# A change to a kernel

A Trainium2 kernel in raw Bass. Each change is traced through the code before it is run; then its result is given, and at the end why.

## The inputs

The reference program's inputs, by name, type and shape:

~~~text
x: float32 [6250, 128]
src: int32 [100000]
dst: int32 [100000]
L0_gnn_W: float32 [128, 128]
L0_gnn_att_src: float32 [8, 16]
L0_gnn_att_dst: float32 [8, 16]
L0_gnn_bias: float32 [128]
L0_gnn_bn_gamma: float32 [128]
L0_gnn_bn_beta: float32 [128]
L1_gnn_W: float32 [128, 128]
L1_gnn_b: float32 [128]
L1_gnn_gamma: float32 [128]
L1_gnn_beta: float32 [128]
L2_gnn_W_pre: float32 [256, 128]
L2_gnn_b_pre: float32 [128]
L2_gnn_W_post: float32 [1664, 128]
L2_gnn_b_post: float32 [128]
L2_gnn_W_lin: float32 [128, 128]
L2_gnn_b_lin: float32 [128]
L2_gnn_gamma: float32 [128]
L2_gnn_beta: float32 [128]
L3_gnn_W_l: float32 [128, 128]
L3_gnn_b_l: float32 [128]
L3_gnn_W_r: float32 [128, 128]
L3_gnn_b_r: float32 [128]
L3_gnn_att: float32 [128]
L3_gnn_bias: float32 [128]
~~~

## The kernel

This version passes the check below. Parts that the changes do not touch are left out, as marked.

~~~python
import concourse.bass as bass
from concourse import mybir
from contextlib import ExitStack
import math
F32, I32, BF16 = mybir.dt.float32, mybir.dt.int32, mybir.dt.bfloat16
ALU, ACT, AX = mybir.AluOpType, mybir.ActivationFunctionType, mybir.AxisListType
P = 128
D = 128
N = 6250
E = 100000
TILES = -(-N // P)
LAST = N - (TILES - 1) * P
CHUNKS = -(-E // P)
FULL = E // P
TAIL = E - FULL * P
GROUP = 8
GROUPS = -(-(CHUNKS + TILES - 1) // GROUP)
STEPS = GROUPS * GROUP
IT = -(-(STEPS + GROUP) // P)
SPAD = IT * P
SLOTS = GROUP * P
BIG = 1e38
HEADS, HF = 8, 16
# ... lines 24 to 31 left out
TG = 7
# ... lines 33 to 35 left out
    def sb(name, shape, dt):
        g[name] = ctx.enter_context(nc.sbuf_tensor(name, shape, dt))
# ... lines 38 to 41 left out
    sb("iota_col", [P, 1], F32)
    sb("ones", [P, P], F32)
    sb("mhalf", [P, P], F32)
    sb("loc", [P, SPAD], F32)
    sb("loc_end", [P, SPAD], F32)
# ... lines 47 to 66 left out
def wait(eng, sem, value):
    if isinstance(value, int) and value <= 0:
        return
    eng.wait_ge(sem, value)
def wait_alone(eng, sem, value, stood):
    if isinstance(value, int) and value <= 0:
        return
    eng.wait_ge(sem, value)
    if not isinstance(value, int):
        eng.sem_inc(stood, 1)
# ... lines 77 to 95 left out
def load_tiles(nc, engine, row, lo, n, top=TILES - 1):
# ... lines 97 to 102 left out
        self.nc, self.ctx, self.prefix, self.all = nc, ctx, prefix, []
# ... lines 104 to 114 left out
        def sb(name, shape, dt):
            return ctx.enter_context(nc.sbuf_tensor(name, shape, dt))
        sem = Semaphores(nc, ctx, "")
# ... lines 118 to 126 left out
        before = sb("before", [P, IT, SPAD], BF16)
# ... lines 128 to 249 left out
                def then(ins):
                    step(ins)
                    dve.wait_ge(v_done, n[0])
# ... lines 253 to 279 left out
                V.tensor_copy(g["iota_col"][:], intp[:, 0:1]).then_inc(consts, 1)
# ... lines 281 to 334 left out
                    V.tensor_scalar(g["loc_end"][:, cols], ps_t[:, 1, 0:P], -1.0, None, ALU.add)
# ... lines 336 to 376 left out
def norm_matmul(nc, g, name, H, W, NC, evacuate, loads=(), stores=(), column=None):
# ... lines 378 to 380 left out
    with ExitStack() as ctx:
        sem = Semaphores(nc, ctx, name)
        SQ = ctx.enter_context(nc.sbuf_tensor(name + "_sq", [P, 2, TG, D], F32))
# ... lines 384 to 406 left out
        with nc.Block() as block:
# ... lines 408 to 461 left out
            def _(dve):
# ... lines 463 to 465 left out
                for j in range(NG + 3):
# ... lines 467 to 472 left out
                    if 0 <= i < NG:
                        dve.wait_ge(squared, i + 1)
                        V.tensor_reduce(var[:, tiles(i)], SQ[:, i % 2], AX.X, ALU.add).then_inc(var_done, 1)
# ... lines 476 to 494 left out
def node_matmul(nc, g, name, SRC, W, NC, evacuate, loads=()):
    per = 512 // NC
    banks = [(u, min(per, TG - u)) for u in range(0, TG, per)]
    with ExitStack() as ctx:
        sem = Semaphores(nc, ctx, name)
# ... lines 500 to 505 left out
        stood = sem("_stood")
# ... lines 507 to 514 left out
        with nc.Block() as block:
# ... lines 516 to 520 left out
            def _(pool):
                def body(i):
                    wait_alone(pool, turned, i, stood)
                    pool.tensor_copy(STG[:], SRC[:, bass.ds(i * TG, TG), :]).then_inc(staged, 1)
                groups(pool, body)
            @block.tensor
            def _(pe):
                if loads:
                    pe.wait_ge(loaded, 16 * len(loads))
                def body(i):
# ... lines 531 to 534 left out
                    wait(pe, taken, i)
# ... lines 536 to 542 left out
            def _(act):
                def body(i):
                    wait_alone(act, turned, i + 1, stood)
                    nc.scalar.copy(HT[:, 0:4, :], TP[:, 0, :].rearrange("p (u n) -> p u n", n=P))
                    nc.scalar.copy(HT[:, 4:TG, :], TP[:, 1, 0:(TG - 4) * P].rearrange("p (u n) -> p u n", n=P)).then_inc(ht_in, 1)
                groups(act, body)
            @block.vector
            def _(dve):
                if loads:
                    dve.wait_ge(loaded, 16 * len(loads))
                def body(i):
                    wait(dve, taken, i)
# ... lines 555 to 562 left out
def batch_norm(nc, g, name, U, H, gamma, beta):
    with ExitStack() as ctx:
        sem = Semaphores(nc, ctx, name)
        SQ = ctx.enter_context(nc.sbuf_tensor(name + "_sq", [P, TILES, D], F32))
# ... lines 567 to 579 left out
        stood = sem("_stood")
        with nc.Block() as block:
# ... lines 582 to 594 left out
                        nc.tensor.matmul(out, g["ones"][:], A[:, bass.ds(t, 1), :].rearrange("p o d -> p (o d)"), start=start, stop=False)
# ... lines 596 to 608 left out
                    nc.tensor.matmul(out, g["ones"][0:LAST, :], A[0:LAST, TILES - 1, :],
                                     start=False, stop=True).then_inc(summed, 1)
# ... lines 611 to 613 left out
            def _(act):
                def square(i):
                    wait_alone(act, centred, i + 1, stood)
                    nc.scalar.activation(SQ[:, bass.ds(i * TG, TG), :], U[:, bass.ds(i * TG, TG), :], ACT.Square).then_inc(squared, 1)
# ... lines 618 to 620 left out
            def _(dve):
                V = nc.vector
                n = [0]
                def then(ins):
                    n[0] += 1
                    ins.then_inc(stat, 1)
                    dve.wait_ge(stat, n[0])
                dve.wait_ge(summed, 1)
                then(V.tensor_scalar(mean[:], PM[:, 0:D], 1.0 / N, None, ALU.mult))
                with dve.Fori(0, NG) as i:
                    group = U[:, bass.ds(i * TG, TG), :]
                    V.tensor_tensor(group, group, per_feature(mean[:], TG), ALU.subtract).then_inc(centred, 1)
# ... lines 633 to 646 left out
        self.eng, self.sem, self.n = eng, sem, before
    def then(self, ins):
        ins.then_inc(self.sem, 1)
        self.n = self.n + 1
        self.eng.wait_ge(self.sem, self.n)
def gather_step(g, pool, table, out, step, gathered):
    pool.indirect_dma_start(out=out, out_offset=None, in_=table,
                            in_offset=bass.IndirectOffsetOnAxis(ap=g["src_idx"][:, step:step + 1], axis=0)).then_inc(gathered, 16)
def onehot_rows(nodes, loc, k):
    return (nodes[:].unsqueeze(1).to_broadcast([P, GROUP, P]),
            loc[:, bass.ds(k * GROUP, GROUP)].unsqueeze(2).to_broadcast([P, GROUP, P]))
class SoftmaxParts:
    def __init__(self, nc, g, ctx, name, heads, ACC, scaled, onehot_type=F32):
        self.nc, self.g, self.heads, self.ACC = nc, g, heads, ACC
        self.scaled = scaled
        self.changes = GROUP + len(scaled)
        def sb(n, shape, dt=F32):
            return ctx.enter_context(nc.sbuf_tensor(name + n, shape, dt))
        self.sem = sem = Semaphores(nc, ctx, name)
        self.LR = sb("LR", [P, 2, SLOTS], BF16)
        self.MS = sb("MS", [heads, 2, SLOTS], BF16)
# ... lines 668 to 674 stand in the diff
        self.fac = sb("fac", [heads, 1])
        self.OH = sb("OH", [heads, P])
        self.LOC = sb("LOC", [P, 4, GROUP])
        self.DG = sb("DG", [heads, heads + 1])
        self.rest = sb("rest", [P, 1])
        self.R = sb("R", [P, heads])
        self.ET = ctx.enter_context(nc.psum_tensor(name + "ET", [heads, SLOTS], F32))
        self.SB = ctx.enter_context(nc.psum_tensor(name + "SB", [P, 512], F32))
        self.OUT = ctx.enter_context(nc.psum_tensor(name + "OUT", [P, 3, 512], F32))
        self.RP = self.SB[:, 256:256 + heads + 1]
        self.gathered = g["gathered"]
        self.base = g["rows_gathered"][:]
        self.locrow_in = [sem(f"locrow_in{b}") for b in range(2)]
        self.masks_in = [sem(f"masks_in{b}") for b in range(2)]
# ... lines 689 to 696 stand in the diff
        self.scores, self.scores_done = self.ET, self.et_done
        self.r_done = sem("r_done")
        self.p_done = sem("p_done")
        self.mm_done = sem("mm_done")
        self.acc_done = sem("acc_done")
        self.maxima_step = sem("maxima_step")
        self.factor_step = sem("factor_step")
        self.loc_in = sem("loc_in")
    def gathers(self, pool, table, G, rows, used, per=1):
        for k in range(GROUPS):
            b = k % 4
            wait(pool, used, per * (k - 3))
            for s in range(GROUP):
                gather_step(self.g, pool, table[:, :], G[:, b, s, 0:rows], k * GROUP + s, self.gathered[b])
    def rows_in(self, sp):
        def locrow(k, c):
            sp.dma_start(self.LR[:, c, :], self.g["row_loc"][bass.ds(k * SLOTS, SLOTS)].partition_broadcast(P)).then_inc(self.locrow_in[c], 16)
# ... lines 714 to 719 stand in the diff
                sp.dma_start(t[:, c, :], self.g[row][bass.ds(k * SLOTS, SLOTS)].partition_broadcast(self.heads)).then_inc(self.masks_in[c], 16)
        in_groups_of_four(sp, body)
# ... lines 722 to 754 stand in the diff
        self.nc.scalar.copy(self.LOC[:, b, :], self.g["loc"][:, bass.ds(k * GROUP, GROUP)]).then_inc(self.loc_in, 1)
    def factor(self, act, k):
        wait_alone(act, self.drop_done, k + 1, self.stood)
        self.nc.scalar.activation(self.fac[:], self.drop[:], ACT.Exp).then_inc(self.fac_done, 1)
    def factor_diagonal(self, dve, k):
        dve.wait_ge(self.fac_done, k + 1)
        h = self.heads
# ... lines 762 to 765 left out
    def read_factors(self, dve, k):
        V, h = self.nc.vector, self.heads
# ... lines 768 to 781 left out
    def additions(self, dve, k, tiles, between):
        V, ACC, R, h = self.nc.vector, self.ACC, self.R, self.heads
# ... lines 784 to 795 left out
        AC = ACC.shape[2]
        for s, t in enumerate(tiles):
            dst = ACC[:, bass.ds(t, 1), :].rearrange("p o c -> p (o c)")
            dve.wait_ge(self.acc_done, done + len(self.scaled) + s)
            V.tensor_tensor(dst, dst, self.OUT[:, s // 3, (s % 3) * AC:(s % 3 + 1) * AC], ALU.add).then_inc(self.acc_done, 1)
            for work in between[s * len(between) // GROUP:(s + 1) * len(between) // GROUP]:
                work()
    def results_read(self, pe, k, last=GROUP - 1):
        wait(pe, self.acc_done, self.changes * k + 1 - (GROUP - 1 - last) if not is_first(k) else 0)
    def close(self, dve):
        dve.wait_ge(self.acc_done, self.changes * GROUPS + 1)
    def finish(self):
        self.sem.clear()
        for b in range(4):
            self.g["rows_gathered"][b] += 16 * GROUP * (GROUPS // 4)
def gat_pass(nc, g, table, destination, ACC):
    heads, hd, AC = HEADS, HF, ACC.shape[2]
    WC = D + heads
    with ExitStack() as ctx:
        def sb(n, shape, dt=F32):
            return ctx.enter_context(nc.sbuf_tensor("e0_" + n, shape, dt))
        parts = SoftmaxParts(nc, g, ctx, "e0_", heads, ACC, (slice(0, D), slice(D, WC)), BF16)
        sem = parts.sem
        G = sb("G", [P, 4, GROUP, WC])
        S = sb("S", [P, 2, GROUP, P])
        APART = sb("APART", [P, GROUP, P])
        Z = sb("Z", [P, GROUP, heads])
        exact = sb("exact", [P, TILES, heads])
        split = sb("split", [P, TILES, 3, heads], BF16)
# ... lines 825 to 831 stand in the diff
        dp_done = sem("dp_done")
# ... lines 833 to 839 stand in the diff
        rh_done = sem("rh_done")
        with nc.Block() as block:
            @block.gpsimd
            def _(pool):
                parts.gathers(pool, table, G, WC, rh_done, 4)
            @block.sync
            def _(sp):
                parts.rows_in(sp)
            @block.scalar
# ... lines 849 to 855 stand in the diff
                    wait_alone(act, s_done, k, parts.stood)
                    for s in range(GROUP):
                        ins = nc.scalar.activation(APART[:, s, :], g["iota_row"][:], ACT.Square,
                                                   bias=parts.LOC[:, b, s:s + 1], scale=-1.0)
                    ins.then_inc(apart_done, 1)
                    wait_alone(act, apart_done, k + 1, parts.stood)
                    wait_alone(act, parts.mm_done, k - 1, parts.stood)
                    nc.scalar.activation(S[:, b % 2], APART[:], ACT.Relu, bias=g["ones"][:, 0:1], scale=-1.0).then_inc(s_done, 1)
                def body(k, i, b):
# ... lines 865 to 871 stand in the diff
            def _(dve):
                V = nc.vector
                c = Count(dve, split_done, 0)
                c.then(V.tensor_copy(split[:, :, 0, :], destination))
                c.then(V.tensor_tensor(exact[:], destination, split[:, :, 0, :], ALU.subtract))
                c.then(V.tensor_copy(split[:, :, 1, :], exact[:]))
# ... lines 878 to 899 stand in the diff
                        dve.wait_ge(parts.gathered[b], parts.base[b] + 16 * GROUP * (i + 1))
                        dve.wait_ge(dp_done, k + 1)
                    else:
                        dve.wait_ge(summed, 3 * k + part)
                    V.tensor_tensor(Z[:], Z[:] if part else G[:, b, :, D:D + heads], dp_view[:, :, part, :],
                                    ALU.add).then_inc(summed, 1)
                def scores(k, b):
                    dve.wait_ge(summed, 3 * k + 3)
                    V.scalar_tensor_tensor(SC[:, b % 2], Z[:], SLOPE, Z[:], ALU.mult, ALU.max).then_inc(score, 1)
                def previous(k, b, between=()):
                    before = None if is_first(k) else k - 1
                    tiles = parts.tiles_of(dve, before)
                    differences(k, b)
                    parts.factor_diagonal(dve, k)
                    parts.accumulate(dve, before, tiles,
                                     [lambda part=part: weighted_rows(k, b, part) for part in range(4)] + list(between))
                    parts.read_factors(dve, k)
                def body(k, i, b):
                    between = []
                    if not is_last(k):
                        nxt = (k + 1, i + (b + 1) // 4, (b + 1) % 4)
                        between += [lambda part=part: score_sums(*nxt, part) for part in range(3)]
                        between.append(lambda: scores(k + 1, b + 1))
                    if is_first(k):
                        for work in between:
                            work()
                    else:
# ... lines 927 to 933 stand in the diff
                in_groups_of_four(dve, body)
                previous(GROUPS - 1, 3)
                parts.accumulate(dve, GROUPS - 1, parts.tiles_of(dve, GROUPS - 1))
                parts.close(dve)
            @block.tensor
            def _(pe):
                def destinations(k, b, tiles):
                    pe.wait_ge(parts.st_done, k + 1)
                    for s, t in enumerate(tiles):
                        ins = nc.tensor.matmul(dp_view[:, s], parts.ST[:, b % 2, s * P:(s + 1) * P],
                                               split[:, bass.ds(t, 1)].rearrange("p o c h -> p (o c h)"), start=True, stop=True)
                    ins.then_inc(dp_done, 1)
                def tiles_of(k):
                    return load_tiles(nc, mybir.EngineType.PE, g["tile_row"], k * GROUP, GROUP)
                def sums(k, b):
                    pe.wait_ge(s_done, k + 1)
                    for s in range(GROUP):
                        if s % 3 == 0:
                            last = min(s + 2, GROUP - 1)
                            pe.wait_ge(rh_done, 4 * k + last // 2 + 1)
                            parts.results_read(pe, k, last)
                        ins = nc.tensor.matmul(parts.OUT[:, s // 3, (s % 3) * AC:(s % 3 + 1) * AC], S[:, b % 2, s, :],
# ... lines 956 to 962 stand in the diff
                        tiles = tiles_of(k + 1)
                    pe.wait_ge(score, k + 1)
                    for s in range(GROUP):
                        ins = nc.tensor.transpose(parts.ET[:, s * P:(s + 1) * P], SC[:, b % 2, s, :], g["eye"][:])
                    ins.then_inc(parts.et_done, 1)
                    if not is_last(k):
                        destinations(k + 1, b + 1, tiles)
                    if not is_first(k):
                        parts.factor_of_nodes(pe, k - 1)
                        sums(k - 1, b + 3)
                    wait_alone(pe, parts.cm_done, k + 1, parts.stood)
                    for s in range(GROUP):
                        ins = nc.tensor.transpose(stab[:, s, :], parts.CM[:, s * P:(s + 1) * P], g["eye"][0:heads, 0:heads])
# ... lines 976 to 980 left out
def gatv2_pass(nc, g, table, minus_xr, ACC, att):
    AC = D + 1
    HALF = GROUP // 2
    with ExitStack() as ctx:
        def sb(n, shape, dt=F32):
            return ctx.enter_context(nc.sbuf_tensor("v_" + n, shape, dt))
        sem = Semaphores(nc, ctx, "v_")
        G = sb("G", [P, 4, GROUP, AC + 1])
        XR = sb("XR", [P, TILES, 3, D], BF16)
        LR = sb("LR", [P, 2, SLOTS], BF16)
        ST = sb("ST", [P, 2, SLOTS], BF16)
        MS = sb("MS", [GROUP, 2, P], BF16)
        ME = sb("ME", [GROUP, 2, P], BF16)
# ... lines 994 to 996 left out
        S = sb("S", [P, 2, GROUP, P])
        RH = sb("RH", [P, GROUP, AC])
        PW = sb("PW", [P, GROUP])
        R = sb("R", [P, 2, GROUP])
# ... lines 1001 to 1007 left out
        CM = sb("CM", [GROUP, P])
        DIF = sb("DIF", [GROUP, P])
        PR = sb("PR", [GROUP, P])
        drop = sb("drop", [GROUP, 1])
# ... lines 1012 to 1016 left out
        ROWS = ctx.enter_context(nc.psum_tensor("v_ROWS", [P, 512], F32))
        nodes, weights = NODES[:, 0:P], NX[:, 0:GROUP]
        scores, factors = ROWS[0:GROUP, 0:P], ROWS[:, P:P + GROUP]
        last_row, before = ROWS[0:1, 160:160 + GROUP], ROWS[0:GROUP, 192:193]
        gathered = g["gathered"]
        base = g["rows_gathered"][:]
        locrow_in = [sem(f"locrow_in{c}") for c in range(2)]
# ... lines 1024 to 1027 left out
        stood = sem("stood")
        st_done = sem("st_done")
# ... lines 1030 to 1040 left out
        cm_done = sem("cm_done")
# ... lines 1042 to 1057 left out
        with nc.Block() as block:
            @block.gpsimd
            def _(pool):
                pool.memset(G[:, :, :, 0:1], 1.0).then_inc(start, 1)
                for k in range(GROUPS):
                    b = k % 4
                    wait(pool, rh_done, GROUP * (k - 3))
# ... lines 1065 to 1067 left out
            def _(sp):
# ... lines 1069 to 1072 left out
                def body(k, i, b):
                    c = b % 2
                    wait(sp, st_done, k - 1)
                    sp.dma_start(LR[:, c, :], g["row_loc"][bass.ds(k * SLOTS, SLOTS)].partition_broadcast(P)).then_inc(locrow_in[c], 16)
                    wait(sp, drop_done, k - 1)
                    for t, row in ((MS, "row_start"), (ME, "row_end"), (MF, "row_first")):
                        sp.dma_start(t[:, c, :], g[row][bass.ds(k * SLOTS, SLOTS)].rearrange("(s e) -> s e", e=P)).then_inc(masks_in[c], 16)
                in_groups_of_four(sp, body)
            @block.scalar
            def _(act):
                for j in range(PARTS):
                    tiles = slice(j * per, (j + 1) * per)
                    nc.scalar.copy(XR[:, tiles, 0, :], minus_xr[:, tiles, :]).then_inc(split_step, 1)
                    act.wait_ge(acc_done, j + 1)
                    nc.scalar.copy(XR[:, tiles, 1, :], minus_xr[:, tiles, :]).then_inc(split_step, 1)
                def destinations(k, h):
                    wait_alone(act, nx_done, 2 * k + h + 1, stood)
                    wait_alone(act, lz_done, 2 * (k - 1) + h + 1, stood)
                    nc.scalar.copy(NXS[:, half(h)], NX[:]).then_inc(nxs_done, 1)
                def exponentials(k):
                    wait_alone(act, drop_done, k + 1, stood)
                    nc.scalar.activation(fac[:], drop[:], ACT.Exp).then_inc(fac_done, 1)
                    wait_alone(act, dif_done, k + 1, stood)
                    nc.scalar.activation(PR[:], DIF[:], ACT.Exp).then_inc(pr_done, 1)
                def weighted_rows(k, b):
                    wait_alone(act, weights_done, k + 1, stood)
                    nc.scalar.copy(PW[:], weights).then_inc(pw_done, 1)
                    wait_alone(act, pw_done, k + 1, stood)
                    for s in range(GROUP):
                        wait_alone(act, mm_done, GROUP * (k - 1) + s + 1, stood)
                        nc.scalar.activation(RH[:, s, :], G[:, b, s, 0:AC], ACT.Copy, scale=PW[:, s:s + 1]).then_inc(rh_done, 1)
# ... lines 1104 to 1113 left out
            def _(dve):
                V = nc.vector
                V.memset(state[:, 0:1], -BIG).then_inc(start, 1)
# ... lines 1117 to 1122 left out
                for j in range(PARTS):
                    tiles = slice(j * per, (j + 1) * per)
                    dve.wait_ge(split_step, 2 * j + 1)
                    V.tensor_tensor(minus_xr[:, tiles, :], minus_xr[:, tiles, :], XR[:, tiles, 0, :], ALU.subtract).then_inc(acc_done, 1)
# ... lines 1127 to 1129 left out
                V.memset(ACC[:], 0.0).then_inc(acc_done, 1)
                dve.wait_ge(whole_in, 32)
                V.tensor_scalar(others[:], first[:], g["iota_col"][:], None, ALU.not_equal).then_inc(start, 1)
                dve.wait_ge(start, 7)
                def node_slots(i, b):
                    c = b % 2
                    dve.wait_ge(locrow_in[c], 16 * (2 * i + b // 2 + 1))
                    V.tensor_scalar(ST[:, c, :], LR[:, c, :], g["iota_col"][:], None, ALU.is_equal).then_inc(st_done, 1)
                def node_slots_ahead(i, b):
                    node_slots(i + (b + 2) // 4, (b + 2) % 4)
# ... lines 1140 to 1152 left out
                def onehots(k, b):
                    wait(dve, mm_done, GROUP * (k - 1))
                    V.tensor_tensor(S[:, b % 2], *onehot_rows(nodes, g["loc"], k), ALU.is_equal).then_inc(s_done, 1)
                def over_steps(k, i, b):
# ... lines 1157 to 1163 left out
                    V.tensor_tensor_scan(out=state[:, lo + 1:lo + 1 + GROUP], data0=whole[:, bass.ds(k * GROUP, GROUP)], data1=last_row,
                                         initial=state[:, lo:lo + 1], op0=ALU.add, op1=ALU.max).then_inc(state_done, 1)
# ... lines 1166 to 1291 left out
def sum_pass(nc, g, table, ACC):
    name = "s_"
    AC = D + 1
    PER = 3
    with ExitStack() as ctx:
        sem = Semaphores(nc, ctx, name)
        G = ctx.enter_context(nc.sbuf_tensor(name + "G", [P, 2, GROUP, AC], F32))
        S = ctx.enter_context(nc.sbuf_tensor(name + "S", [P, 2, GROUP, P], F32))
# ... lines 1300 to 1303 left out
        stood = sem("p_stood")
# ... lines 1305 to 1309 left out
        with nc.Block() as block:
# ... lines 1311 to 1340 left out
            def _(pe):
                pe.wait_ge(start, 1)
                def body(k, i, b):
                    wait(pe, acc_done, 1 + GROUP * (k - 1) if not isinstance(k, int) or k >= 2 else 0)
# ... lines 1345 to 1354 left out
def moments_pass(nc, g, table, ACC):
    name = "m_"
    Q = 4
    with ExitStack() as ctx:
        def sb(n, shape, dt=F32):
            return ctx.enter_context(nc.sbuf_tensor(name + n, shape, dt))
        sem = Semaphores(nc, ctx, name)
        G = sb("G", [P, Q, GROUP, D])
        SQ = sb("SQ", [P, GROUP, D])
        S = sb("S", [P, 2, GROUP, P])
        SE = sb("SE", [P, 2, GROUP, P])
        MS = sb("MS", [P, 2, SLOTS], BF16)
        MN = sb("MN", [P, SLOTS], BF16)
        XT = sb("XT", [P, 2, 2, SLOTS])
# ... lines 1369 to 1375 left out
        stood = sem("p_stood")
# ... lines 1377 to 1381 left out
        sq_done = sem("sq_done")
# ... lines 1383 to 1386 left out
        with nc.Block() as block:
            @block.gpsimd
            def _(pool):
                for k in range(GROUPS):
                    wait(pool, step_done, (k - Q + 1) * GROUP)
# ... lines 1392 to 1394 left out
            def _(sp):
                def body(k, i, b):
                    wait(sp, scanned, 2 * (k - 1))
                    sp.dma_start(MS[:, b % 2, :], g["row_start"][bass.ds(k * SLOTS, SLOTS)].partition_broadcast(P)).then_inc(masks_in[b % 2], 16)
                in_groups_of_four(sp, body)
            @block.scalar
            def _(act):
                def minus_masks(k, i, b):
                    wait_alone(act, masks_in[b % 2], 16 * (2 * i + b // 2 + 1), stood)
                    wait_alone(act, scanned, 2 * k - 1, stood)
                    nc.scalar.activation(MN[:], MS[:, b % 2, :], ACT.Copy, scale=-1.0).then_inc(mn_done, 1)
                def back(k, i, b):
                    wait_alone(act, gathered[b], base[b] + 16 * GROUP * (i + 1), stood)
                    wait_alone(act, step_done, k * GROUP, stood)
                    nc.scalar.activation(SQ[:], G[:, b], ACT.Square).then_inc(sq_done, 1)
                    for q in range(4):
                        wait_alone(act, bk_done, 4 * k + q + 1, stood)
                        if q >= 2:
                            wait_alone(act, step_done, k * GROUP + 2 * (q - 1), stood)
                        nc.scalar.copy(XB[:, q % 2], BK[:, q % 2, :].rearrange("p (s m d) -> p s m d", s=2, m=2)).then_inc(xb_done, 1)
# ... lines 1415 to 1422 left out
            def _(dve):
# ... lines 1424 to 1442 left out
                V.memset(ACC[:], 0.0).then_inc(acc_done, 1)
                V.memset(XT[:, 1, 0, SLOTS - 1:SLOTS], BIG).then_inc(start, 1)
                V.memset(XT[:, 1, 1, SLOTS - 1:SLOTS], -BIG).then_inc(start, 1)
                dve.wait_ge(start, 2)
                def body(k, i, b):
# ... lines 1448 to 1453 left out
                    for m, (mask, op) in enumerate(((MN[:], ALU.min), (MS[:, c, :], ALU.max))):
                        wait(dve, scanned, 2 * k)
                        V.tensor_tensor_scan(out=XT[:, c, m, :], data0=mask, data1=GT[:],
                                             initial=XT[:, 1 - c, m, SLOTS - 1:SLOTS], op0=ALU.add, op1=op).then_inc(scanned, 1)
# ... lines 1458 to 1465 left out
                dve.wait_ge(acc_done, GROUP * GROUPS + 1)
            @block.tensor
            def _(pe):
                def turn(k, i, b):
                    wait(pe, scanned, 2 * k)
# ... lines 1471 to 1474 left out
                def turn_back(k, c, q):
                    wait(pe, xb_done, 4 * k + q - 1)
# ... lines 1477 to 1481 left out
                def sums(k, b):
# ... lines 1483 to 1486 left out
                    pe.wait_ge(sq_done, k + 1)
                    for s in range(GROUP):
                        bank = s % 4
                        pe.wait_ge(xb_done, 4 * k + s // 2 + 1)
                        wait(pe, acc_done, k * GROUP + s - 2)
                        nc.tensor.matmul(OUT[:, bank, 0:D], S[:, c, s, :], G[:, b, s, :], start=True, stop=True)
                        nc.tensor.matmul(OUT[:, bank, D:3 * D], SE[:, c, s, :], XB[:, (s // 2) % 2, s % 2].rearrange("p m d -> p (m d)"), start=True, stop=True)
                        nc.tensor.matmul(OUT[:, bank, 3 * D:4 * D], S[:, c, s, :], SQ[:, s, :], start=True, stop=True).then_inc(step_done, 1)
# ... lines 1495 to 1507 left out
def layer_gat(nc, g, w):
    with ExitStack() as ctx:
        sem = Semaphores(nc, ctx, "")
        H = ctx.enter_context(nc.sbuf_tensor("H0", [P, TILES, D], F32))
        XPA = ctx.enter_context(nc.sbuf_tensor("XPA", [P, TILES, D + 2 * HEADS], F32))
        with ExitStack() as c2:
            def sb(n, shape):
                return c2.enter_context(nc.sbuf_tensor("g0_" + n, shape, F32))
# ... lines 1516 to 1524 left out
            with nc.psum_tensor("g0_PW", [P, 2, 512], F32) as PW, nc.Block() as block:
# ... lines 1526 to 1531 left out
                def _(pe):
# ... lines 1533 to 1535 left out
                    nc.tensor.matmul(PW[:, 1, 0:2 * HEADS], WT[:], AB[:], start=True, stop=True).then_inc(turned, 1)
                @block.vector
                def _(dve):
# ... lines 1539 to 1542 left out
                    c.then(V.tensor_copy(WT[:], PW[:, 0, 0:D]))
                    c.then(V.tensor_scalar(first[:], g["iota_row"][:, 0:HEADS], -float(HF), g["iota_col"][:], ALU.mult, ALU.add))
                    c.then(V.tensor_scalar(mask[:], first[:], 0.0, None, ALU.is_ge))
                    c.then(V.scalar_tensor_tensor(mask[:], first[:], float(HF), mask[:], ALU.is_lt, ALU.mult))
                    V.tensor_scalar(AB[:, 0:HEADS], mask[:], att[:, 0:1], None, ALU.mult)
                    c.then(V.tensor_scalar(AB[:, HEADS:2 * HEADS], mask[:], att[:, 1:2], None, ALU.mult))
                    dve.wait_ge(turned, 2)
                    c.then(V.tensor_copy(W[:, D:D + 2 * HEADS], PW[:, 1, 0:2 * HEADS]))
# ... lines 1551 to 1557 stand in the diff
            def sb(n, shape):
                return c2.enter_context(nc.sbuf_tensor("f0_" + n, shape, F32))
            bias = sb("bias", [P, D])
            none = sb("none", [P, TILES])
            es = sb("es", [P, TILES, HEADS])
            mx = sb("mx", [P, TILES, HEADS])
            r = sb("r", [P, TILES, HEADS])
            loaded = sem("f0_loaded")
            chain = sem("f0_chain")
            exps = sem("f0_exps")
            with nc.Block() as block:
                @block.sync
                def _(sp):
                    sp.dma_start(bias[:], w["L0_gnn_bias"].partition_broadcast(P)).then_inc(loaded, 16)
                @block.scalar
                def _(act):
                    act.wait_ge(chain, 8)
                    nc.scalar.activation(r[:], r[:], ACT.Exp).then_inc(exps, 1)
                    nc.scalar.activation(es[:], es[:], ACT.Exp).then_inc(exps, 1)
                @block.vector
                def _(dve):
                    V = nc.vector
# ... lines 1580 to 1586 stand in the diff
                    c.then(V.tensor_tensor(es[:], es[:], mx[:], ALU.max))
                    c.then(V.tensor_tensor(mx[:], r[:], es[:], ALU.max))
                    c.then(V.tensor_tensor(r[:], r[:], mx[:], ALU.subtract))
                    c.then(V.tensor_tensor(es[:], es[:], mx[:], ALU.subtract))
                    dve.wait_ge(exps, 2)
                    c.then(V.tensor_tensor(mx[:], den, r[:], ALU.mult))
                    c.then(V.scalar_tensor_tensor(mx[:], mx[:], SOFTMAX_EPS, es[:], ALU.add, ALU.add))
# ... lines 1594 to 1596 left out
                    for h in range(HEADS):
                        cols = slice(h * HF, (h + 1) * HF)
                        wide = [P, TILES, HF]
                        V.tensor_tensor(U[:, :, cols], ACC[:, :, cols], r[:, :, h:h + 1].to_broadcast(wide), ALU.mult)
# ... lines 1601 to 1607 left out
def layer_gcn(nc, g, w):
    with ExitStack() as ctx:
        sem = Semaphores(nc, ctx, "")
# ... lines 1611 to 1618 left out
        ACC = ctx.enter_context(nc.sbuf_tensor("ACC1", [P, TILES, D + 1], F32))
# ... lines 1620 to 1622 left out
        bias = ctx.enter_context(nc.sbuf_tensor("b1", [P, D], F32))
# ... lines 1624 to 1644 left out
def layer_pna(nc, g, w):
    with ExitStack() as ctx:
        sem = Semaphores(nc, ctx, "")
# ... lines 1648 to 1655 left out
        ACC = ctx.enter_context(nc.sbuf_tensor("ACC2", [P, TILES, 4 * D], F32))
# ... lines 1657 to 1661 left out
        has = ctx.enter_context(nc.sbuf_tensor("has", [P, TILES], F32))
        with ExitStack() as c2:
# ... lines 1664 to 1666 left out
            bias = c2.enter_context(nc.sbuf_tensor("b2", [P, D], F32))
# ... lines 1668 to 1672 left out
            with nc.Block() as block:
# ... lines 1674 to 1677 left out
                def _(act):
                    act.wait_ge(chain, 1)
                    nc.scalar.activation(s2[:], rd[:], ACT.Ln, bias=g["ones"][:, 0:1]).then_inc(logs, 1)
                    act.wait_ge(chain, 4)
                    nc.scalar.activation(T[:], mean, ACT.Square).then_inc(logs, 1)
# ... lines 1683 to 1716 left out
def post_matmul(nc, g, w, ACC, H, s1, s2, U):
    PARTS = 13
    with ExitStack() as ctx:
        def sb(n, shape):
            return ctx.enter_context(nc.sbuf_tensor("p_" + n, shape, F32))
        sem = Semaphores(nc, ctx, "")
        WF = sb("WF", [P, PARTS, D])
        BIAS = sb("BIAS", [P, D])
        with ExitStack() as c2:
# ... lines 1726 to 1739 left out
            with nc.Block() as block:
                @block.sync
                def _(sp):
                    sp.dma_start(WP[:], w["L2_gnn_W_post"].rearrange("(k p) d -> p k d", p=P)).then_inc(loaded, 16)
                    sp.dma_start(WL[:], w["L2_gnn_W_lin"]).then_inc(loaded, 16)
                    sp.dma_start(bp[:], w["L2_gnn_b_post"].unsqueeze(1)).then_inc(loaded, 16)
                    sp.dma_start(bl[:], w["L2_gnn_b_lin"].partition_broadcast(P)).then_inc(loaded, 16)
                @block.tensor
                def _(pe):
                    pe.wait_ge(loaded, 64)
                    for k in range(PARTS + 1):
                        if k < PARTS:
                            wait(pe, turned_in, k - 1)
                            nc.tensor.transpose(PT[:, k % 2, 0:P], WP[:, k, :], g["eye"][:]).then_inc(turned, 1)
                        if k >= 1:
                            pe.wait_ge(turned_in, k)
                            wait(pe, fused_in, k - 2)
# ... lines 1757 to 1761 left out
                def _(act):
                    for k in range(PARTS):
                        act.wait_ge(turned, k + 1)
                        wait(act, fused, k - 1)
                        nc.scalar.copy(WPT[:, k % 2, :], PT[:, k % 2, 0:P]).then_inc(turned_in, 1)
                @block.vector
                def _(dve):
                    V = nc.vector
                    dve.wait_ge(loaded, 64)
                    V.tensor_scalar(bpr[:], g["ones"][:], bp[:], None, ALU.mult).then_inc(bias_rep, 1)
# ... lines 1772 to 1783 left out
        stood = sem("p_stood")
# ... lines 1785 to 1844 left out
def layer_gatv2(nc, g, w, out):
    with ExitStack() as ctx:
        sem = Semaphores(nc, ctx, "")
        XR = ctx.enter_context(nc.sbuf_tensor("XR3n", [P, TILES, D], F32))
        att = ctx.enter_context(nc.sbuf_tensor("att3", [D, 1], F32))
        bias = ctx.enter_context(nc.sbuf_tensor("bias3", [P, D], F32))
        with ExitStack() as c2:
# ... lines 1852 to 1861 left out
            with nc.psum_tensor("PW3", [P, 2, 512], F32) as PW, nc.Block() as block:
# ... lines 1863 to 1895 left out
        ACC = ctx.enter_context(nc.sbuf_tensor("ACC3", [P, TILES, D + 1], F32))
# ... lines 1897 to 1944 left out
~~~

## The check

Each version is built for the chip and then run in the instruction-level simulator with its race detector on. The run must end, and the outputs must be finite and agree with the reference within bounds. A version can fail by a data race, a semaphore race, a deadlock, NaN or inf, wrong values, a read of memory that it has not written, or a refusal by the build. The simulator fills memory that was never written with NaN and refuses most reads of bytes that still belong to an earlier tile.

## Change 1, to the kernel above

~~~diff
--- before.py
+++ after.py
@@ -668,7 +668,8 @@
         self.ME = sb("ME", [heads, 2, SLOTS], BF16)
         self.LF = sb("LF", [heads, 2])
         self.ST = sb("ST", [P, 2, SLOTS], onehot_type)
-        self.FW = sb("FW", [heads, 2, SLOTS])
+        self.last = sb("last", [heads, 2])
+        self.SQ = sb("SQ", [P, SLOTS], BF16)
         self.CM = sb("CM", [heads, SLOTS])
         self.cont = sb("cont", [heads, 1])
         self.drop = sb("drop", [heads, 1])
@@ -689,8 +690,11 @@
         self.start = sem("start")
         self.stood = sem("stood")
         self.st_done = sem("st_done")
+        self.lf_done = sem("lf_done")
+        self.sq_done = sem("sq_done")
         self.et_done = sem("et_done")
         self.cm_done = sem("cm_done")
+        self.cm_step = sem("cm_step")
         self.drop_done = sem("drop_done")
         self.fac_done = sem("fac_done")
         self.dg_done = sem("dg_done")
@@ -714,6 +718,7 @@
         def body(k, i, b):
             c = b % 2
             wait(sp, self.st_done, k - 1)
+            wait(sp, self.lf_done, k - 1)
             locrow(k, c)
             wait(sp, self.drop_done, k - 1)
             for t, row in ((self.MS, "row_start"), (self.ME, "row_end")):
@@ -722,33 +727,42 @@
     def prepare(self, dve):
         V = self.nc.vector
         V.memset(self.ACC[:], 0.0).then_inc(self.acc_done, 1)
-        V.memset(self.FW[:, 1, SLOTS - 1:SLOTS], -BIG).then_inc(self.start, 1)
+        V.memset(self.last[:, 1:2], -BIG).then_inc(self.start, 1)
         V.memset(self.DG[:, self.heads:self.heads + 1], 1.0 / self.heads).then_inc(self.start, 1)
-        self.node_slots(dve, 0, 0)
-        self.node_slots(dve, 0, 1)
+        self.first_slots(dve, 0, 0)
+        self.first_slots(dve, 0, 1)
         dve.wait_ge(self.start, 2)
-    def node_slots(self, dve, i, b):
+    def first_slots(self, dve, i, b):
         V, c = self.nc.vector, b % 2
         dve.wait_ge(self.locrow_in[c], 16 * (2 * i + b // 2 + 1))
-        V.tensor_copy(self.LF[:, c:c + 1], self.LR[0:self.heads, c, 0:1])
-        V.tensor_scalar(self.ST[:, c, :], self.LR[:, c, :], self.g["iota_col"][:], None, ALU.is_equal).then_inc(self.st_done, 1)
-    def node_slots_ahead(self, dve, i, b):
-        self.node_slots(dve, i + (b + 2) // 4, (b + 2) % 4)
+        V.tensor_copy(self.LF[:, c:c + 1], self.LR[0:self.heads, c, 0:1]).then_inc(self.lf_done, 1)
+    def first_slots_ahead(self, dve, i, b):
+        self.first_slots(dve, i + (b + 2) // 4, (b + 2) % 4)
+    def node_slots(self, act, k, i, b, read):
+        c = b % 2
+        wait_alone(act, self.locrow_in[c], 16 * (2 * i + b // 2 + 1), self.stood)
+        if not isinstance(k, int) or k > 0:
+            wait_alone(act, self.st_done, k, self.stood)
+        self.nc.scalar.activation(self.SQ[:], self.LR[:, c, :], ACT.Square, bias=self.g["iota_col"][:], scale=-1.0).then_inc(self.sq_done, 1)
+        wait_alone(act, self.sq_done, k + 1, self.stood)
+        wait_alone(act, read, k - 1, self.stood)
+        self.nc.scalar.activation(self.ST[:, c, :], self.SQ[:], ACT.Relu, bias=self.g["ones"][:, 0:1], scale=-1.0).then_inc(self.st_done, 1)
     def running_maxima(self, dve, k, i, b):
         V, p = self.nc.vector, b % 2
-        FW, CM, drop = self.FW, self.CM, self.drop
+        last, CM, drop = self.last, self.CM, self.drop
         dve.wait_ge(self.masks_in[p], 32 * (2 * i + b // 2 + 1))
         dve.wait_ge(self.scores_done, k + 1)
-        V.tensor_tensor_scan(out=FW[:, p, :], data0=self.MS[:, p, :], data1=self.scores[:],
-                             initial=FW[:, 1 - p, SLOTS - 1:SLOTS], op0=ALU.add, op1=ALU.max).then_inc(self.maxima_step, 1)
-        dve.wait_ge(self.st_done, k + 1)
+        V.tensor_tensor_scan(out=self.ET[:], data0=self.MS[:, p, :], data1=self.ET[:],
+                             initial=last[:, 1 - p:2 - p], op0=ALU.add, op1=ALU.max).then_inc(self.maxima_step, 1)
+        dve.wait_ge(self.lf_done, k + 1)
         V.tensor_scalar(self.OH[:], self.g["iota_row"][0:self.heads, :], self.LF[:, p:p + 1], None, ALU.is_equal)
         V.tensor_scalar(self.cont[:], self.MS[:, p, 0:1], -0.5, None, ALU.is_ge).then_inc(self.maxima_step, 1)
         dve.wait_ge(self.maxima_step, 3 * k + 2)
-        V.tensor_tensor_scan(out=CM[:, ::-1], data0=self.ME[:, p, ::-1], data1=FW[:, p, ::-1],
-                             initial=-BIG, op0=ALU.add, op1=ALU.max).then_inc(self.cm_done, 1)
-        dve.wait_ge(self.cm_done, k + 1)
-        V.tensor_tensor(drop[:], FW[:, 1 - p, SLOTS - 1:SLOTS], CM[:, 0:1], ALU.subtract).then_inc(self.maxima_step, 1)
+        V.tensor_tensor_scan(out=CM[:, ::-1], data0=self.ME[:, p, ::-1], data1=self.ET[:, ::-1],
+                             initial=-BIG, op0=ALU.add, op1=ALU.max).then_inc(self.cm_step, 1)
+        V.tensor_copy(last[:, p:p + 1], self.ET[:, SLOTS - 1:SLOTS]).then_inc(self.cm_done, 1)
+        dve.wait_ge(self.cm_step, k + 1)
+        V.tensor_tensor(drop[:], last[:, 1 - p:2 - p], CM[:, 0:1], ALU.subtract).then_inc(self.maxima_step, 1)
         dve.wait_ge(self.maxima_step, 3 * k + 3)
         V.tensor_tensor(drop[:], drop[:], self.cont[:], ALU.mult).then_inc(self.drop_done, 1)
     def edge_nodes(self, k, b):
@@ -825,7 +839,10 @@
         SC = sb("SC", [P, 2, GROUP, heads])
         DIF = sb("DIF", [P, GROUP, heads])
         RH = sb("RH", [P, 2, GROUP, AC])
+        has = sb("has", [P, SPAD])
         DP = ctx.enter_context(nc.psum_tensor("e0_DP", [P, 512], F32))
+        PP = ctx.enter_context(nc.psum_tensor("e0_PP", [P, 512], F32))
+        weight = PP[:, 0:GROUP * heads].rearrange("p (s h) -> p s h", h=heads)
         dp_view = DP[:, 0:GROUP * 3 * heads].rearrange("p (s c h) -> p s c h", c=3, h=heads)
         stab = parts.SB[:, 0:GROUP * heads].rearrange("p (s h) -> p s h", h=heads)
         split_done = sem("split_done")
@@ -833,7 +850,7 @@
         apart_done = sem("apart_done")
         summed = sem("summed")
         score = sem("score")
-        has_done = sem("has_done")
+        exp_done = sem("exp_done")
         s_done = sem("s_done")
         stab_done = sem("stab_done")
         dif_done = sem("dif_done")
@@ -849,7 +866,9 @@
             def _(act):
                 def weights(k, b):
                     wait_alone(act, dif_done, k + 1, parts.stood)
-                    nc.scalar.activation(RH[:, b % 2, :, D:D + heads], DIF[:], ACT.Exp).then_inc(parts.p_done, 1)
+                    nc.scalar.activation(RH[:, b % 2, :, D:D + heads], DIF[:], ACT.Exp).then_inc(exp_done, 1)
+                    wait_alone(act, exp_done, k + 1, parts.stood)
+                    nc.scalar.copy(weight, RH[:, b % 2, :, D:D + heads]).then_inc(parts.p_done, 1)
                 def onehots(k, b):
                     parts.edge_nodes(k, b)
                     wait_alone(act, parts.loc_in, k + 1, parts.stood)
@@ -865,7 +884,11 @@
                     if not is_first(k):
                         weights(k - 1, b + 3)
                     onehots(k, b)
+                    if not (isinstance(k, int) and k >= GROUPS - 2):
+                        parts.node_slots(act, k + 2, i + (b + 2) // 4, (b + 2) % 4, dp_done)
                     parts.factor(act, k)
+                parts.node_slots(act, 0, 0, 0, dp_done)
+                parts.node_slots(act, 1, 0, 1, dp_done)
                 in_groups_of_four(act, body)
                 weights(GROUPS - 1, 3)
             @block.vector
@@ -878,22 +901,20 @@
                 c.then(V.tensor_tensor(exact[:], exact[:], split[:, :, 1, :], ALU.subtract))
                 c.then(V.tensor_copy(split[:, :, 2, :], exact[:]))
                 parts.prepare(dve)
+                c.then(V.tensor_scalar(has[:], g["loc_end"][:], 0.0, None, ALU.is_ge))
                 def differences(k, b):
                     p = b % 2
                     dve.wait_ge(stab_done, k + 1)
                     V.tensor_tensor(DIF[:], SC[:, p], stab, ALU.subtract).then_inc(dif_done, 1)
-                    V.tensor_scalar(RH[:, p, :, AC - 1:AC], g["loc_end"][:, bass.ds(k * GROUP, GROUP)].unsqueeze(2),
-                                    0.0, None, ALU.is_ge).then_inc(has_done, 1)
-                    dve.wait_ge(has_done, k + 1)
                     V.tensor_tensor(RH[:, p, :, WC:WC + heads], stab,
-                                    RH[:, p, :, AC - 1:AC].to_broadcast([P, GROUP, heads]), ALU.mult)
+                                    has[:, bass.ds(k * GROUP, GROUP)].unsqueeze(2).to_broadcast([P, GROUP, heads]), ALU.mult)
                 def weighted_rows(k, b, part):
                     if part == 0:
                         dve.wait_ge(parts.p_done, k + 1)
                     steps = slice(part * GROUP // 4, (part + 1) * GROUP // 4)
                     V.tensor_tensor(RH[:, b % 2, steps, 0:D].rearrange("p s (h f) -> p s h f", h=heads),
                                     G[:, b, steps, 0:D].rearrange("p s (h f) -> p s h f", h=heads),
-                                    RH[:, b % 2, steps, D:D + heads].unsqueeze(3).to_broadcast([P, GROUP // 4, heads, hd]),
+                                    weight[:, steps, :].unsqueeze(3).to_broadcast([P, GROUP // 4, heads, hd]),
                                     ALU.mult).then_inc(rh_done, 1)
                 def score_sums(k, i, b, part):
                     if part == 0:
@@ -927,7 +948,7 @@
                         previous(k - 1, (b + 3) % 4, between)
                     parts.running_maxima(dve, k, i, b)
                     if not (isinstance(k, int) and k >= GROUPS - 2):
-                        parts.node_slots_ahead(dve, i, b)
+                        parts.first_slots_ahead(dve, i, b)
                 for part in range(3):
                     score_sums(0, 0, 0, part)
                 scores(0, 0)
@@ -956,7 +977,7 @@
                                                RH[:, b % 2, s, :], start=True, stop=True)
                     ins.then_inc(parts.mm_done, 1)
                 tiles = tiles_of(0)
-                pe.wait_ge(split_done, 5)
+                pe.wait_ge(split_done, 6)
                 destinations(0, 0, tiles)
                 def body(k, i, b):
                     if not is_last(k):
@@ -1551,7 +1572,7 @@
             norm_matmul(nc, g, "nm0", H, W[:], D + 2 * HEADS,
                         lambda i, t, m, ps, k: nc.vector.tensor_copy(XPA[:, t:t + m, :], ps),
                         stores=((g["tab0"], XPA[:, :, 0:D + HEADS], True),))
-        ACC = ctx.enter_context(nc.sbuf_tensor("ACC0", [P, TILES, D + 2 * HEADS + 1], F32))
+        ACC = ctx.enter_context(nc.sbuf_tensor("ACC0", [P, TILES, D + 2 * HEADS], F32))
         gat_pass(nc, g, g["tab0"], XPA[:, :, D + HEADS:D + 2 * HEADS], ACC)
         U = ctx.enter_context(nc.sbuf_tensor("U0", [P, TILES, D], F32))
         with ExitStack() as c2:
@@ -1580,7 +1601,7 @@
                     c = Count(dve, chain, 0)
                     th = [P, TILES, HEADS]
                     den, big = ACC[:, :, D:D + HEADS], ACC[:, :, D + HEADS:D + 2 * HEADS]
-                    c.then(V.tensor_scalar(none[:], ACC[:, :, D + 2 * HEADS], -1.0, BIG, ALU.add, ALU.mult))
+                    c.then(V.tensor_scalar(none[:], ACC[:, :, D], 0.5, -BIG, ALU.is_lt, ALU.mult))
                     c.then(V.tensor_tensor(r[:], big, none[:].unsqueeze(2).to_broadcast(th), ALU.add))
                     c.then(V.tensor_tensor(es[:], XPA[:, :, D:D + HEADS], XPA[:, :, D + HEADS:], ALU.add))
                     c.then(V.tensor_scalar(mx[:], es[:], SLOPE, None, ALU.mult))
~~~

### Trace

1. Hunks in order.
 - `FW` goes. `last` [heads,2] and `SQ` [P,1024] bf16 come.
 - Semaphores `lf_done`, `sq_done`, `cm_step` are added.
 - SP also waits `lf_done` before refilling `LR`.
 - `prepare`/`first_slots` write `last` and `LF` on DVE. `node_slots` moves to ACT and writes `SQ` and `ST`.
 - `running_maxima` scans `ET` (PSUM) in place, and the copy into `last` carries `cm_done`.
 - `has` [P,896] and PSUM tensor `PP` are added. `has_done` becomes `exp_done`.
 - ACT `weights` adds a copy into `PP`. ACT's body calls `node_slots` for k+2.
 - `has` is computed once. `weighted_rows` reads `weight` from PSUM.
 - The PE start wait goes from 5 to 6.
 - `ACC0` loses one column, and `none` is derived from column D.

2. Space. PSUM: `ET` is 1024 fp32 = 4 KiB = 2 banks, `SB` 1, `OUT` 3, `DP` 1, `PP` 1, in all 8 of 8. The other printed PSUM tensors are in scoped contexts such as `with nc.psum_tensor("g0_PW"...)`. SBUF: -8192 (`FW`), -196 (`ACC0`), -64 (`RH`), +8, +2048, +3584 is a net decrease.

3. Can `ET` be overwritten by PE while DVE still uses it? PE body k ends with `wait_alone(pe, parts.cm_done, k + 1, ...)`, and the transposes for k+1 follow it. `cm_done` is raised by the copy of `ET[:, SLOTS-1]`, issued after the reverse scan. The Trainium skill's PSUM page calls the VectorE queue strict FIFO, so both reads precede the increment. The same increment covers `CM`, written by the scan one instruction earlier. The kernel already relies on this pattern: in `layer_gat` the first `AB` half has no increment and the next instruction's increment stands for both. This closes.

4. Operands of the in-place scan. `data0` is `MS` in SBUF and `data1` is `ET` in PSUM, so there is one PSUM tensor input. The output is fp32, a 4-byte write, at the same elements as the input, each read before its own result is written. The reverse scan waits `maxima_step` 3k+2: for k=0 the first scan and `cont` make 2; for k=5, 15+2=17. `tensor_copy` into `last` also comes after that wait. Legal and ordered.

5. Does scan k read `last[:, 1-p]` before copy k-1 has landed? DVE never waits on `cm_done`. It waits `et_done` k+1, which PE raises in body k, after waiting `cm_done` k in body k-1. The order is transitive. For k=0, `last[:,1:2]` is memset and `start` 2 is awaited. The copy at k writes column p, while `drop` reads column 1-p. The copy at k+1 writes that column after the wait for `maxima_step` 3k+3.

6. `CM` reuse: scan k+1 waits `et_done` k+2, raised after PE's transposes of `CM` for k on the in-order PE. `drop` waits `cm_step` k+1, raised by the reverse scan itself.

7. `LF`: `first_slots` runs for 0 and 1, then for k+2 after each `running_maxima(k)`, so the value k+1 exists at k. `LF[c]` is rewritten after the wait for 3k+2 has covered the `OH` read. `LR[c]` for k is refilled after `st_done` k-1 and `lf_done` k-1. ACT's `LR` read is finished by then, since the Relu waits `sq_done`. Each `locrow_in[c]` has one DMA in flight, and both waiters have passed the previous value before the next DMA. No semaphore race follows.

8. `node_slots` on ACT. k=0: `locrow_in[0]` 16, Square, `sq_done` 1, Relu, `st_done` 1. k=1: `st_done` 1 guards `SQ`. k=2 (from body 0): `locrow_in[0]` 32, `st_done` 2, `dp_done` 1, so PE's reads of `ST[0]` by `destinations(0)` are over. k=103, called from body 101: `dp_done` 102 means `destinations(101)` is done. Values: the bf16 square is 0 for a match and at least 1 otherwise, so Relu(1-sq) gives 1 or 0. `iota_col` and `ones` are fp32 SBUF operands from setup.

9. Deadlock? ACT body k, before `factor(k)`, needs `locrow(k+2)`. SP reaches it after masks(k+1), which need `drop_done` k, produced by DVE body k-1. It also needs `dp_done` k+1, from PE body k-1. PE body k-1 needs `score` k, `st_done` k+1 (ACT body k-2), `rh_done` of k-2 and `cm_done` k. DVE body k-1 needs `fac_done` k-1 (ACT body k-2) and `p_done` k-1 (ACT body k-1). Nothing there needs ACT body k. At startup SP issues `locrow(0)`, masks(0), `locrow(1)` unblocked, while `locrow(2)` needs one `st_done` and one `lf_done`. No cycle.

10. `PP`: ACT writes it after `exp_done` k+1 and then raises `p_done`. DVE part 0 waits `p_done` k+1. Could ACT write k+1 during DVE reads of k? ACT waits `dif_done` k+2, raised by `differences(k+1)`, which DVE issues in the following `previous`, after all four `weighted_rows(k)`. FIFO closes it, the bank conflict included. `G` is in SBUF, so there is one PSUM input.

11. `RH` and `DIF`. PE reads `RH`'s exp columns after `rh_done`, which follows `p_done`, which follows the exp. `DIF` is rewritten after DVE's `p_done` wait, which still covers the exp. The removed `has_done` wait guarded only the column in `RH`. `has` is finished by `c.then`, with Count at 5 earlier steps, so PE's 6 is reached. The slice ends at 832 of 896.

12. Width: AC = 144 and three pieces take 432 of 512. `RH` columns 0:128, 128:136 and 136:144 are all written. The scaled slices cover 0:136 as before. Lines 784 to 795 are left out; the printed additions use `ACC.shape[2]`.

13. Is `ACC[:, :, D] < 0.5` a sound emptiness test? Stab is the segment's running maximum, so the maximal edge weighs exp(0), about 1, and later factors for an unchanged maximum are exp(0) too. Thus den is at least about 1 with edges and 0 without. The product gives 0 or -1e38, as the old (count-1)*BIG did.

14. Weighing: no printed line gives a fault. The riskiest new access is the in-place write of `ET` beside PE's next transposes, closed by `wait_alone(pe, parts.cm_done, k + 1, parts.stood)` with the increment on the last `ET` reader. Next is the exact use of 8 banks. The forecast is that the version passes.

Verdict before the run: it passes the check (chance of passing: 88 in 100).

### Result

The version passed the check. It also gave the right result on a Trainium2 chip.

## Why change 1 passed

A near version failed with a data race:

~~~text
RaceCondition: Single-core race (core 0)
WRITE(e0_LR) without proper synchronization with prior op READ(e0_LR) which is DVE instruction #232, but this WRITE is only synchronized with DVE instructions through #223. The current op is SDMA packets on HWDGE queue of SP (qSPDynamicHW) engines 0,1,2,3,4,5,6,7,8,9,10,11,12,13,14,15 (#36 on engine 0).
Prior Instruction I-4884 : DVE TensorCopy wait:S[e0_locrow_in0]>=16 out=[dt.float32@e0_LF_set:[[2, 8], [1, 1]]] in=[dt.bfloat16@e0_LR_set:[[2048, 8], [1, 1]]]  update:S[e0_lf_done]++1
[cut]
~~~

From that version to this one:

~~~diff
--- before.py
+++ after.py
@@ -719,4 +719,5 @@
             c = b % 2
             wait(sp, self.st_done, k - 1)
+            wait(sp, self.lf_done, k - 1)
             locrow(k, c)
             wait(sp, self.drop_done, k - 1)
~~~

The place most easily broken is the refill of `LR`. Two engines now read each slot: ACT through the Square in `node_slots`, and DVE through `V.tensor_copy(self.LF[:, c:c + 1], self.LR[0:self.heads, c, 0:1])`. `st_done` is raised by ACT's Relu, so it vouches only for ACT's read. In the original kernel the copy and the `ST` compare sat together on DVE, and the compare's increment of `st_done` covered the copy as well.

In the near version the only wait directly before `locrow(k, c)` was `st_done` k-1, and at k = 2 the earlier `drop_done` waits of SP's stream still ask for nothing. Its message names exactly this pair: the write of `e0_LR` by the SP queue against the DVE TensorCopy into `e0_LF`, #232, while that write was ordered only behind DVE through #223. The prior copy waits `locrow_in0` >= 16, so it is the read for group 0, and the write is likely the refill for k = 2.

The added line `wait(sp, self.lf_done, k - 1)` asks at k = 2 for one `lf_done`, raised by that very copy. In general k-1 increments cover groups 0 to k-2, and group k-2 is the last user of the slot. The deciding rule, that a DMA overwrite must be ordered behind the read of every engine that reads the slot, directly or through an engine that had waited for it, fits the message. The code shows which semaphore stands for which reader.

The trace in hindsight. The forecast was right. Step 7 decided it: it put the refill after both `st_done` k-1, which covers ACT's read, and `lf_done` k-1, which covers the DVE copy. The near version shows the need of the second wait; the first stands in both versions. Two steps go beyond the printed code: step 13 takes the denominator's size and the old column's meaning partly from scaling lines that are left out, and step 4 gives no source for "each read before its own result is written". The pass in the simulator and the right result on the chip settle both doubts for these inputs.

To carry over. When one of two reads of a DMA-filled slot moves to another engine, list every remaining reader and check that the semaphores the refill waits on cover each one's read, directly or through an engine that had waited for it.
